# A change to a kernel

A Trainium2 kernel in raw Bass. Each change is traced through the code before it is run; then its result is given, and at the end why.

## The inputs

From the reference program:

~~~python
kernel_name = 'mk_early_fusion_embed_d2_tok_img256_r4_55a93a'
~~~

The reference program's inputs, by name, type and shape:

~~~text
x: float32 [16, 3, 96, 96]
x_txt: int32 [16, 512]
L0_tok_W: float32 [64, 768]
L0_tok_b: float32 [64]
L0_txt_W: float32 [50257, 64]
L0_attn_norm_g: float32 [64]
L0_attn_norm_b: float32 [64]
L0_attn_wq: float32 [64, 64]
L0_attn_bq: float32 [64]
L0_attn_wk: float32 [64, 64]
L0_attn_bk: float32 [64]
L0_attn_wv: float32 [64, 64]
L0_attn_bv: float32 [64]
L0_attn_w1: float32 [64, 128]
L0_attn_b1: float32 [128]
L0_attn_w2: float32 [128, 64]
L0_attn_b2: float32 [64]
L0_attn_fnorm_g: float32 [64]
L0_attn_fnorm_b: float32 [64]
L0_ffn_gate_w: float32 [64, 8]
L0_ffn_gate_b: float32 [8]
L0_ffn_w1: float32 [8, 64, 256]
L0_ffn_b1: float32 [8, 256]
L0_ffn_w2: float32 [8, 256, 64]
L0_ffn_b2: float32 [8, 64]
L1_attn_W_qkv: float32 [192, 64]
L1_attn_b_qkv: float32 [192]
L1_attn_kln_w: float32 [16, 1, 4]
L1_attn_kln_b: float32 [16, 1, 4]
L1_attn_vln_w: float32 [16, 1, 4]
L1_attn_vln_b: float32 [16, 1, 4]
L1_attn_W_proj: float32 [64, 64]
L1_attn_b_proj: float32 [64]
L1_ffn_Wr: float32 [64, 8]
L1_ffn_br: float32 [8]
L1_ffn_ln_g: float32 [8, 64]
L1_ffn_ln_b: float32 [8, 64]
L1_ffn_W1: float32 [8, 64, 256]
L1_ffn_b1: float32 [8, 256]
L1_ffn_W2: float32 [8, 256, 64]
L1_ffn_b2: float32 [8, 64]
~~~

## The kernel

This version passes the check below. Parts that the changes do not touch are left out, as marked.

~~~python
from contextlib import ExitStack
import concourse.bass as bass
from concourse import mybir
F32 = mybir.dt.float32
F32R = mybir.dt.float32r
BF16 = mybir.dt.bfloat16
I32 = mybir.dt.int32
ALU = mybir.AluOpType
ACT = mybir.ActivationFunctionType
AX = mybir.AxisListType.X
P = 128
NB, N_IMG, N_TXT, D = 16, 36, 512, 64
N = N_IMG + N_TXT
SLOTS = 5
IMG = 4
TXT = N_TXT // P
NPAD = SLOTS * P
KC = 6
E = 8
F_ATTN = 128
F_MOE = 256
J = F_MOE // P
CAP = -(-5 * NB * N // (4 * E))
ET = -(-CAP // P)
CP = ET * P
DROPPED = 1.0e6
EPS = 1e-5
SCALE = D ** -0.5
# ... lines 29 to 34 stand in the diff
UNITS = 3
XS5 = 3
HC = 4
FMAX = 3.4028234663852886e38
PER = dict(norm1a=11, norm1b=4, qk_low=3, vals=1, resid=2, norm2a=12, norm2b=5, norm3a=10, norm3b=3, gate=6, place=7,
           mixed=12, weighted=5, norm4=3, kvnorm=3, fold=3, resid2=11, norm5=5, route_a=10, route_b=6)
class Steps:
    def __init__(self, engine, sem, name, b, done=0):
        self.engine, self.sem, self.name = engine, sem, name
# ... lines 44 to 47 left out
    def sync(self):
        self.engine.wait_ge(self.sem, self.n)
# ... lines 50 to 54 left out
    def take(self, pe, banks, sem, value):
        before = {self.reader[k] for k in banks if k in self.reader}
        for s, v in before:
            pe.wait_ge(s, v)
        for k in banks:
            self.reader[k] = (sem, value)
def early_fusion_kernel(nc, i, out):
    with ExitStack() as ctx:
        def sb(name, shape, dt=F32):
            return ctx.enter_context(nc.sbuf_tensor(name, shape, dt))
        def pair(name, shape, dt=F32, depth=2):
            return [sb(f"{name}{k}", shape, dt) for k in range(depth)]
        sems = {}
        def sem(name):
            if name not in sems:
                sems[name] = ctx.enter_context(nc.semaphore(name))
            return sems[name]
        psum = ctx.enter_context(nc.psum_tensor("psum", [P, 8 * 512], F32))
        def bank(k, n=1):
            return psum[:, 512 * k:512 * (k + n)]
# ... lines 75 to 78 left out
        X = sb("X", [P, NB, SLOTS, D])
        scratch = sb("scratch", [P, 5120])
        early_x = X[:].rearrange("p b s c -> p (b s c)")
        patches = early_x[:, 0:KC * NB * N_IMG].rearrange("p (k n) -> p k n", k=KC)
        ew1 = scratch[:, 0:E * F_MOE]
        fw1 = scratch[:, E * F_MOE:2 * E * F_MOE]
# ... lines 85 to 91 left out
        split = {}
        for name, cols in (("wq", P), ("wk", P), ("wv", D), ("w1", F_ATTN), ("gw", E), ("wr", E),
                           ("ew1", E * F_MOE), ("fw1", E * F_MOE)):
            split[name] = (sb(name + "_hi", [P, cols], F32R), sb(name + "_lo", [P, cols], F32R))
        bq, bk, bv = sb("bq", [P, 1]), sb("bk", [P, 1]), sb("bv", [P, D])
        fb1 = sb("fb1", [P, E * J])
        ctr_w, ctr_b = sb("ctr_w", [P, 4 * D // HC]), sb("ctr_b", [P, 2 * D // HC])
        ak, av = sb("ak", [D + 1, D]), sb("av", [D + 1, D])
# ... lines 100 to 117 left out
        vv = pair("vv", [P, SLOTS, D])
        prob_t = sb("prob", [P, SLOTS, N])
        prob = [prob_t[:, s, :] for s in range(SLOTS)]
# ... lines 121 to 125 left out
        eq, oh1 = sb("eq", [P, SLOTS, E]), sb("oh1", [P, SLOTS, E])
        oh_b = pair("oh_b", [P, SLOTS + 1, E], BF16)
# ... lines 128 to 137 stand in the diff
            return a.unsqueeze(2).to_broadcast([a.shape[0], a.shape[1], n])
        def bs(a, k):
            return a.unsqueeze(1).to_broadcast([a.shape[0], k, a.shape[1]])
        def halves(k):
            return bank(k, 2).rearrange("p (h n) -> p h n", h=2)[:, :, 0:HALF]
        def turned(k):
            return bank(k)[:, 0:4 * D].rearrange("p (r g c) -> p r g c", r=2, g=2)
# ... lines 145 to 156 stand in the diff
        LATE = [n for n in w if n not in EARLY + MIDDLE + ["ids", "tok_w"]]
        EARLY_BY_SP = 12
        EARLY_IN, MIDDLE_IN, LATE_IN = 16 * len(EARLY), 16 * (len(MIDDLE) + 1), 16 * (len(LATE) + 1)
        B_STEPS = [(e, c) for e in range(E) for c in range(0, ET, 4)]
        NU = len(B_STEPS)
        UE = NU // E
        def piece(start, *shape):
            size = 1
# ... lines 165 to 176 left out
        part = [piece(at0 + k * RIGHT, RIGHT) for k in range(PARTS)]
# ... lines 178 to 189 left out
        pre, gel = vv[0], vv[1]
        good = rr[0]
        hl5, xs5 = hl3[0:2], (xs2[0], xs2[1], xs3[0])
        xs4 = ot
        ratio = pair("ratio", [P, SLOTS])
# ... lines 195 to 201 stand in the diff
            return bank(k, 2).rearrange("p (h n) -> p h n", h=2)[:, :, 0:RIGHT]
        def by_slot(k, n):
            return bank(k)[:, 0:SLOTS * n].rearrange("p (s n) -> p s n", s=SLOTS)
# ... lines 205 to 221 stand in the diff
            engine.wait_ge(sem("top_w"), 4)
            if b >= 1:
                engine.wait_ge(sem("mixed"), (b - 1) * PER["mixed"] + 2)
            st(engine.tensor_tensor(yg[b % 2][:], yg[b % 2][:], bc(top_w[:, b, :], D), ALU.mult))
# ... lines 226 to 262 left out
            pool.wait_ge(sem("norm2a"), NB * PER["norm2a"])
            pool.wait_ge(sem("norm2b"), NB * PER["norm2b"])
# ... lines 265 to 307 left out
        def pe_second(pe):
# ... lines 309 to 314 left out
                banks.take(pe, TOKENS, sem("kv_b"), b + 1)
                pe.wait_ge(sem("xs4"), b + 1)
                pairs_by(pe, 0, xs4[b % 2][:], w["wkv"]).then_inc(sem("kv_prod"), 1)
# ... lines 318 to 354 left out
            def route(b):
                banks.take(pe, TURN2, sem("route_a"), b * PER["route_a"] + 1)
                pe.wait_ge(sem("xs5"), 2 * (b + 1))
                for s in range(SLOTS):
                    at0 = s % 2 * ODD + s // 2 * P
                    for k in range(2):
                        last = pe.matmul(bank(1)[:, s * E:(s + 1) * E], xs5[b % XS5][:, at0:at0 + P], split["wr"][k][:], start=(k == 0), stop=(k == 1))
# ... lines 362 to 367 stand in the diff
                k = (e * J + j) * P
                for h, z in enumerate(SIDES):
                    last = two(pe, bank(2 + 2 * j + h)[:, 0:z], split["fw1"], xs5[b % XS5][:, h * ODD:h * ODD + z], slice(k, k + P))
                last.then_inc(sem("up"), 1)
            def down(n):
                b, e = unit(n)
                banks.take(pe, (6 + n % 2,), sem("weigh"), n + 1)
                for j in range(J):
                    pe.wait_ge(sem("gelu"), J * n + j + 1)
                    for h, z in enumerate(SIDES):
                        last = pe.matmul(bank(6 + n % 2)[h * D:(h + 1) * D, 0:z], w["fw2"][:, e * J + j, :], hid[(J * n + j) % (J * UNITS)][:, h, 0:z], start=(j == 0), stop=(j == J - 1))
# ... lines 379 to 399 left out
        def act_second(act):
# ... lines 401 to 420 left out
                act.wait_ge(sem("kv_b"), b + 1)
# ... lines 422 to 458 left out
            table = dict(roots4=roots4, roots_kv=roots_kv, roots5=roots5, stack4=stack4, square=square, gelu_proj=gelu_proj, stack5_even=stack5_even, stack5_odd=stack5_odd, high5=high5, copy_w8=copy_w8)
            for tick in range(-PERIOD, TICKS):
                for j in range(J):
                    if (n := moe(tick, *GELU_AT[j])) is not None:
                        gelu(n, j)
                for name, b in due(tick, ACT_AT, table):
                    table[name](b)
# ... lines 466 to 471 stand in the diff
            dve.wait_ge(sem("gap_exp"), 1)
            flat = top_w[:].rearrange("p b s -> p (b s)")
            dve.tensor_reduce(flat, gap[:].rearrange("p b s e -> p (b s) e"), AX, ALU.add).then_inc(sem("top_w"), 1)
# ... lines 475 to 478 left out
            dve.tensor_tensor(top_w[:], top_w[:], kept[:], ALU.mult).then_inc(sem("top_w"), 1)
# ... lines 480 to 512 left out
                dve.tensor_tensor(kvt[:], bank(0, 2)[:, 0:SLOTS * 2 * D].rearrange("p (s c) -> p s c", s=SLOTS), bs(w["kv_b"][:], SLOTS), ALU.add).then_inc(sem("kv_b"), 1)
# ... lines 514 to 525 left out
            def kvnorm(b):
# ... lines 527 to 529 left out
                for side in range(2):
                    ins = dve.tensor_tensor(kvn[:, :, side, 0:D].rearrange("p s (g c) -> p s g c", c=HC), groups(kvt[:, :, side * D:(side + 1) * D]),
# ... lines 532 to 536 left out
                def f(b):
                    dve.wait_ge(sem(product), b + 1)
                    dve.tensor_copy(dst, src).then_inc(sem(name), 1)
# ... lines 540 to 663 left out
            def finish(b):
                dve.wait_ge(sem("back"), b + 1)
                dve.tensor_tensor(H[:, b], H[:, b], by_slot(1, D), ALU.add).then_inc(sem("finish"), 1)
            table = dict(mixed=mixed, mixed_stats=mixed_stats, norm4=norm4, kv_b=kv_b, sum_squares=sum_squares, kvnorm_inv=kvnorm_inv, kvnorm=kvnorm, own_heads=own_heads,
# ... lines 668 to 671 left out
            for tick in range(-PERIOD, TICKS):
                if (n := moe(tick, *WEIGH_AT)) is not None:
# ... lines 674 to 679 stand in the diff
        ACT_AT = ((32, "roots4"), (90, "roots5"), (58, "roots_kv"), (96, "high5"), (101, "stack5_even"), (105, "stack5_odd"), (47, "stack4"), (52, "square"), (85, "gelu_proj"), (128, "copy_w8"))
        DVE_AT = ((16, "mixed"), (18, "mixed_stats"), (40, "norm4"), (51, "kv_b"), (55, "sum_squares"), (59, "kvnorm_inv"), (60, "kvnorm"), (64, "gram_s"), (68, "p1_s"), (72, "own_heads"),
                  (76, "add_input"), (80, "fold"), (84, "pre_bias"), (87, "resid2"), (88, "resid2_stats"), (93, "norm5"), (97, "low5"), (112, "route_logits"), (115, "route_first"),
                  (117, "route_next"), (121, "route_second"), (123, "route_shares"), (189, "finish"))
        def store_expert(sp, e):
            sp.wait_ge(sem("b_yo"), UE * (e + 1))
            sp.dma_start(expert_out[e * CP:(e + 1) * CP, :].rearrange("(p t) c -> p t c", p=P), yo[e % 2][:]).then_inc(sem(f"expert_out{e % 2}"), 16)
        @block.sync
        def _(sp):
            for n in EARLY[:EARLY_BY_SP]:
                sp.dma_start(w[n][:], i[n]).then_inc(sem("early_in"), 16)
            sp.dma_start(fw1, i["fw1"]).then_inc(sem("middle_in"), 16)
            for n in MIDDLE:
                sp.dma_start(w[n][:], i[n]).then_inc(sem("middle_in"), 16)
            sp.dma_start(ew1, i["ew1"]).then_inc(sem("late_in"), 16)
            for n in LATE:
                sp.dma_start(w[n][:], i[n]).then_inc(sem("late_in"), 16)
            sp.wait_ge(sem("zero_set"), 1)
            for e in range(E):
                sp.dma_start(slots_buf[e * CP:(e + 1) * CP, :].rearrange("(p t) c -> p t c", p=P), zeros[:].unsqueeze(1).to_broadcast([P, ET, 2 * D])).then_inc(sem("slots_zeroed"), 16)
            for k in range(4):
                sp.wait_ge(sem(f"scattered{k}"), 16 * SLOTS * NB // 4)
            for e in range(E):
# ... lines 703 to 709 stand in the diff
            store_expert(sp, E - 2)
            store_expert(sp, E - 1)
            outputs(sp)
        @block.gpsimd
# ... lines 714 to 732 stand in the diff
                pool.wait_ge(sem("norm1b"), (b + 1) * PER["norm1b"])
                pool.tensor_tensor(H[:, b], H[:, b], bs(w["fb"][:], SLOTS), ALU.add).then_inc(sem("offset"), 1)
            def low1(b):
                pool.wait_ge(sem("high1"), b + 1)
                h = hl1[b % 2]
                pool.tensor_tensor(h[:, :, D:2 * D].bitcast(F32R), xt[:], h[:, :, 0:D], ALU.subtract).then_inc(sem("low1"), 1)
            def low3(b):
# ... lines 740 to 754 stand in the diff
            for s in range(SLOTS):
                rows = P if s < TXT else N_IMG
                last = pe.transpose(bank(dst_bank, 2)[0:cols, s * P:s * P + rows], src[0:rows, s, :], ident[0:rows, 0:rows])
            return last
        def turn_pairs(pe, src, k):
            for i in range(3):
                rows, cols = (P, 2 * D) if i < 2 else (N_IMG, D)
                last = pe.transpose(bank(k)[0:cols, i * P:i * P + rows], src[0:rows, 2 * i:2 * i + cols // D, :].rearrange("p s c -> p (s c)"), ident[0:rows, 0:rows])
            return last
        def turn_some(pe, src, k, slots):
            for i, s in enumerate(slots):
                rows = P if s < TXT else N_IMG
                last = pe.transpose(bank(k)[:, i * P:i * P + rows], src[0:rows, s, :], ident[0:rows, 0:rows])
# ... lines 768 to 778 left out
        def two(pe, dst, parts, rhs, cols=slice(None)):
# ... lines 780 to 787 left out
        def _(pe):
# ... lines 789 to 806 left out
                pe.wait_ge(sem("low1"), b + 1)
                turn(pe, hl1[b % 2], 0).then_inc(sem("t1"), 1)
# ... lines 809 to 818 left out
            def v(b):
                banks.take(pe, LOW, sem("vals"), b + 1)
                pe.wait_ge(sem("xs1"), b + 1)
                tokens_by(pe, bank(7)[:, 0:SLOTS * D].rearrange("p (s c) -> p s c", s=SLOTS), xs1[b % 2], split["wv"], slice(0, D)).then_inc(sem("v_prod"), 1)
            spans = ((0, LEFT), (LEFT, N))
            def scores(b, s):
                if s == 0:
                    pe.wait_ge(sem("qk_low"), (b + 1) * PER["qk_low"])
                for h, (a, z) in enumerate(spans):
                    n = b * 2 * SLOTS + 2 * s + h
                    banks.take(pe, (SCORE[h],), sem("relu"), n + 1)
# ... lines 830 to 845 stand in the diff
                turn_back(pe, ot[b % 2], 0).then_inc(sem("o_turn"), 1)
            def t2(b):
                banks.take(pe, TURN, sem("xs2"), b + 1)
                pe.wait_ge(sem("low2"), b + 1)
                turn(pe, hl2[b % 2], 0).then_inc(sem("t2"), 1)
            def ffn1(b):
                banks.take(pe, WIDE, sem("ff"), b + 1)
                pe.wait_ge(sem("xs2"), b + 1)
                for h in range(2):
                    last = two(pe, bank(2 + h)[:, 0:HALF], split["w1"], xs2[b % 2][:, h * HALF:(h + 1) * HALF])
                last.then_inc(sem("ffn1"), 1)
            def ffn2(b):
                banks.take(pe, LOW, sem("yt"), b + 1)
                pe.wait_ge(sem("ff"), b + 1)
                for h, (a, z) in enumerate(spans):
                    last = pe.matmul(bank(7)[h * D:(h + 1) * D, 0:z - a], w["w2"][:], ff[b % 2][:, a:z], start=True, stop=True)
                last.then_inc(sem("ffn2"), 1)
            def y_turn(b):
                banks.take(pe, TURN, sem("norm2a"), b * PER["norm2a"] + 2)
                pe.wait_ge(sem("yt"), b + 1)
                turn_back(pe, yt[b % 2], 0).then_inc(sem("y_turn"), 1)
            def t3(b):
                banks.take(pe, TURN, sem("xs3"), b + 1)
                pe.wait_ge(sem("low3"), b + 1)
                turn(pe, hl3[b % 4], 0).then_inc(sem("t3"), 1)
            def gate(b):
                banks.take(pe, LOW, sem("gate"), b * PER["gate"] + 1)
                pe.wait_ge(sem("xs3"), b + 1)
                tokens_by(pe, bank(7)[:, 0:SLOTS * E].rearrange("p (s e) -> p s e", s=SLOTS), xs3[b % 2], split["gw"], slice(0, E)).then_inc(sem("gate_prod"), 1)
            def count(b):
                banks.take(pe, LOW, sem("place"), b * PER["place"] + 2)
                pe.wait_ge(sem("gate"), (b + 1) * PER["gate"])
                o, dst = oh_b[b % 2], bank(7)[:, 0:(SLOTS + 1) * E].rearrange("p (s e) -> p s e", e=E)
                last = pe.matmul(dst, tri_b[:], o[:], start=True, stop=False, skip_group_check=True)
                for s in (IMG, 0, 1, 2, 3):
                    rows = N_IMG if s == IMG else P
                    first = 0 if s == IMG else s + 1
                    if first < TXT:
                        pe.matmul(dst[:, first:TXT, :], ones_b[0:rows, :], bs(o[0:rows, s, :], TXT - first), start=False, stop=False, skip_group_check=True)
                    last = pe.matmul(dst[:, SLOTS, :], ones_b[0:rows, :], o[0:rows, s, :], start=False, stop=(s == 3), skip_group_check=True)
                last.then_inc(sem("count"), 1)
            def moe_bias(pe):
                pe.wait_ge(sem("middle_in"), MIDDLE_IN)
# ... lines 889 to 907 stand in the diff
                    pe.wait_ge(sem(f"xl_in{e % 2}"), 16 * (e // 2 + 1))
                banks.take(pe, (u % 2,), sem("b_bx"), u + 1)
                for k, t in enumerate(range(c, min(c + 4, ET))):
                    last = pe.transpose(bank(u % 2)[:, k * P:(k + 1) * P], xl[e % 2][:, t, :], ident[:])
                last.then_inc(sem("b_turn"), 1)
# ... lines 913 to 918 left out
                    two(pe, bank(2 + j)[:, 0:n], split["ew1"], bx[u % 2][:, 0:n], slice((e * J + j) * P, (e * J + j + 1) * P)).then_inc(sem(f"b_up{j}"), 1)
            def b_down(u):
# ... lines 921 to 923 left out
                for j in range(J):
                    pe.wait_ge(sem(f"b_relu{j}"), u + 1)
                    for h, (a, z) in enumerate(((0, LEFT), (LEFT, n))):
                        last = pe.matmul(bank(4 + u % 2)[h * D:(h + 1) * D, 0:z - a], w["ew2"][:, e * J + j, :], bg[u % 2][:, j, a:z], start=(j == 0), stop=(j == J - 1))
                last.then_inc(sem("b_down"), 1)
            def b_back(u):
                e, c = B_STEPS[u]
                banks.take(pe, (6 + u % 2,), sem("b_yo"), u + 1)
                pe.wait_ge(sem("b_by"), u + 1)
# ... lines 933 to 939 stand in the diff
                        f(step - lag)
            pe_second(pe)
        @block.scalar
        def _(act):
# ... lines 944 to 956 left out
                act.wait_ge(sem("norm1a"), (b + 1) * PER["norm1a"])
                if b >= 2:
                    act.wait_ge(sem("norm1b"), (b - 2) * PER["norm1b"] + 1)
                act.activation(sd1[b % 2][:, 0, :], mv1[b % 2][:, :, 1], ACT.Sqrt, bias=eps_t[:, 0:1])
                act.activation(sd1[b % 2][:, 1, :], mv1[b % 2][:, :, 1], ACT.Sqrt, bias=eps_t[:, 1:2], scale=1.0 + EPS).then_inc(sem("roots1"), 1)
            def high1(b):
                act.wait_ge(sem("norm1b"), (b + 1) * PER["norm1b"])
                if b >= 2:
                    act.wait_ge(sem("t1"), b - 1)
                act.activation(hl1[b % 2][:, :, 0:D].bitcast(F32R), xt[:], ACT.Identity).then_inc(sem("high1"), 1)
            def high2(b):
                act.wait_ge(sem("resid"), (b + 1) * PER["resid"])
                if b >= 2:
                    act.wait_ge(sem("t2"), b - 1)
                act.activation(hl2[b % 2][:, :, 0:D].bitcast(F32R), rr[b % 2][:], ACT.Identity).then_inc(sem("high2"), 1)
            def high3(b):
                act.wait_ge(sem("norm3b"), (b + 1) * PER["norm3b"])
                if b >= 4:
                    act.wait_ge(sem(f"scattered{b % 4}"), 16 * SLOTS * (b // 4))
                    act.wait_ge(sem("t3"), b - 3)
                act.activation(hl3[b % 4][:, :, 0:D].bitcast(F32R), xt3[:], ACT.Identity).then_inc(sem("high3"), 1)
            def stack1(b):
                act.wait_ge(sem("t1"), b + 1)
# ... lines 980 to 983 left out
            def q_high(b):
                act.wait_ge(sem("qk_prod"), 2 * b + 1)
                if b >= 2:
                    act.wait_ge(sem("scores"), (b - 1) * 2 * SLOTS)
                act.activation(qst[b % 2][:].rearrange("p (h n) -> p h n", h=2), halves(2), ACT.Identity, bias=bq[:]).then_inc(sem("qk_high"), 1)
            def k_high(b):
                act.wait_ge(sem("qk_prod"), 2 * b + 2)
                act.activation(kh[b % 2][:, 0:N].rearrange("p (h n) -> p h n", h=2), halves(2), ACT.Identity, bias=bk[:]).then_inc(sem("qk_high"), 1)
            def relu(b, s):
                for h, (a, z) in enumerate(((0, LEFT), (LEFT, N))):
                    act.wait_ge(sem("scores"), b * 2 * SLOTS + 2 * s + h + 1)
# ... lines 995 to 1000 stand in the diff
                    act.wait_ge(sem("o_turn"), b - 1)
                act.activation(ot[b % 2][:], bank(6)[:, 0:RIGHT], ACT.Identity).then_inc(sem("ot"), 1)
            def stack2(b):
                act.wait_ge(sem("t2"), b + 1)
                if b >= 2:
                    act.wait_ge(sem("ffn1"), b - 1)
                act.activation(xs2[b % 2][:, 0:N], bank(0, 2)[:, 0:N], ACT.Identity).then_inc(sem("xs2"), 1)
            def ffn_relu(b):
                act.wait_ge(sem("ffn1"), b + 1)
                if b >= 2:
                    act.wait_ge(sem("ffn2"), b - 1)
                act.activation(ff[b % 2][:].rearrange("p (h n) -> p h n", h=2), halves(2), ACT.Relu, bias=w["b1"][:]).then_inc(sem("ff"), 1)
            def y_copy(b):
                act.wait_ge(sem("ffn2"), b + 1)
                if b >= 2:
                    act.wait_ge(sem("y_turn"), b - 1)
# ... lines 1017 to 1022 left out
            def root2(b):
                root(b, "norm2", mv2, sd2)
            def root3(b):
                root(b, "norm3", mv3, sd3)
            def stack3(b):
                act.wait_ge(sem("t3"), b + 1)
# ... lines 1029 to 1049 stand in the diff
                e, c = B_STEPS[u]
                n = P * (min(c + 4, ET) - c)
                act.wait_ge(sem("b_turn"), u + 1)
                if u >= 2:
                    act.wait_ge(sem("b_up1"), u - 1)
                act.activation(bx[u % 2][:, 0:n], bank(u % 2)[:, 0:n], ACT.Identity).then_inc(sem("b_bx"), 1)
# ... lines 1056 to 1078 left out
        def _(dve):
            n_prep = [0]
            def step_of(ins):
                ins.then_inc(sem("prep_steps"), 1)
                n_prep[0] += 1
            def sync():
                dve.wait_ge(sem("prep_steps"), n_prep[0])
# ... lines 1086 to 1108 left out
            def split_weights(sources):
                for n, src in sources:
                    step_of(dve.tensor_copy(split[n][0][:], src))
                sync()
                for n, src in sources:
                    step_of(dve.tensor_tensor(split[n][1][:], src, split[n][0][:].bitcast(F32), ALU.subtract))
                sync()
# ... lines 1116 to 1147 stand in the diff
                if b >= 2:
                    dve.wait_ge(sem("roots1"), b - 1)
                st(dve.tensor_tensor(H[:, b, 0:TXT, :], emb[b % 2][:], w["pe"][:], ALU.add))
# ... lines 1151 to 1153 left out
            def norm1b(b):
                st = Steps(dve, sem("norm1b"), "norm1b", b)
                dve.wait_ge(sem("roots1"), b + 1)
                dve.wait_ge(sem("norm1a"), (b + 1) * PER["norm1a"])
                if b >= 1:
                    dve.wait_ge(sem("low1"), b)
# ... lines 1160 to 1179 left out
                    dve.wait_ge(sem("attend"), (b - 1) * SLOTS)
                dve.tensor_tensor(vv[b % 2][:], bank(7)[:, 0:SLOTS * D].rearrange("p (s c) -> p s c", s=SLOTS), bs(bv[:], SLOTS), ALU.add).then_inc(sem("vals"), 1)
            def resid(b):
                st = Steps(dve, sem("resid"), "resid", b)
                dve.wait_ge(sem("o_turn"), b + 1)
# ... lines 1185 to 1189 left out
                dve.wait_ge(sem("high2"), b + 1)
                h = hl2[b % 2]
                dve.tensor_tensor(h[:, :, D:2 * D].bitcast(F32R), rr[b % 2][:], h[:, :, 0:D], ALU.subtract).then_inc(sem("low2"), 1)
            def norm2a(b):
                st = Steps(dve, sem("norm2a"), "norm2a", b)
                dve.wait_ge(sem("y_turn"), b + 1)
# ... lines 1196 to 1203 left out
            def norm2b(b):
                st = Steps(dve, sem("norm2b"), "norm2b", b)
                dve.wait_ge(sem("root_norm2"), b + 1)
                dve.wait_ge(sem("norm2a"), (b + 1) * PER["norm2a"])
# ... lines 1208 to 1212 left out
                st(dve.tensor_tensor(zt[:], zt[:], bs(w["fg"][:], SLOTS), ALU.mult))
                st.sync()
                dve.wait_ge(sem("offset"), b + 1)
                st(dve.tensor_tensor(H[:, b], H[:, b], zt[:], ALU.add))
                st.close()
# ... lines 1218 to 1223 stand in the diff
                st.close()
            def norm3b(b):
                st = Steps(dve, sem("norm3b"), "norm3b", b)
                dve.wait_ge(sem("root_norm3"), b + 1)
                dve.wait_ge(sem("norm3a"), (b + 1) * PER["norm3a"])
                if b >= 1:
                    dve.wait_ge(sem("low3"), b)
# ... lines 1231 to 1236 left out
            def gate(b):
                st = Steps(dve, sem("gate"), "gate", b)
                dve.wait_ge(sem("gate_prod"), b + 1)
                if b >= 2:
                    dve.wait_ge(sem("count"), b - 1)
# ... lines 1242 to 1253 left out
            def place(b):
                st = Steps(dve, sem("place"), "place", b)
                dve.wait_ge(sem("count"), b + 1)
# ... lines 1257 to 1262 left out
                st(dve.scalar_tensor_tensor(out=pl[:], in0=ov[:], scalar=DROPPED, in1=pl[:], op0=ALU.mult, op1=ALU.add))
                st.sync()
                st(dve.tensor_tensor(pl[:], pl[:], oh_b[b % 2][:, 0:SLOTS, :], ALU.mult))
                st.sync()
                st(dve.tensor_reduce(slot_f[:, b, :], pl[:], AX, ALU.add))
                st.sync()
# ... lines 1269 to 1281 stand in the diff
                dve.wait_ge(sem("b_up1"), u + 1)
                if u >= 2:
                    dve.wait_ge(sem("b_down"), u - 1)
                dve.tensor_scalar(bg[u % 2][:, 1, 0:n], bank(3)[:, 0:n], w["eb1"][:, e * J + 1:e * J + 2], 0.0, ALU.add, ALU.max).then_inc(sem("b_relu1"), 1)
# ... lines 1286 to 1326 left out
    kv_b = np.concatenate([qkv_b[:, 1].reshape(D), qkv_b[:, 2].reshape(D)])
# ... lines 1328 to 1374 left out
~~~

## The check

Each version is built for the chip and then run in the instruction-level simulator with its race detector on. The run must end, and the outputs must be finite and agree with the reference within bounds. A version can fail by a data race, a semaphore race, a deadlock, NaN or inf, wrong values, a read of memory that it has not written, or a refusal by the build. The simulator fills memory that was never written with NaN and refuses most reads of bytes that still belong to an earlier tile.

## Change 1, to the kernel above

~~~diff
--- before.py
+++ after.py
@@ -29,6 +29,7 @@
 HALF = N // 2
 LEFT = 2 * P
 RIGHT = N - LEFT
+POS = 8
 SIDES = (RIGHT, LEFT)
 ODD = 3 * P
 PARTS = 3
@@ -128,10 +129,10 @@
         pl, ov = sb("pl", [P, SLOTS, E]), sb("ov", [P, SLOTS, E])
         def cut(start, k, shape):
             size = shape[0] * shape[1]
-            return scratch[:, start + k * size:start + (k + 1) * size].rearrange("p (a c) -> p a c", a=shape[0])
+            return early_x[:, start + k * size:start + (k + 1) * size].rearrange("p (a c) -> p a c", a=shape[0])
         xl = [cut(0, k, (ET, 2 * D)) for k in range(2)]
         yo = [cut(2 * ET * 2 * D, k, (ET, D)) for k in range(2)]
-        by = [scratch[:, 6 * ET * D + k * LEFT:6 * ET * D + (k + 1) * LEFT] for k in range(2)]
+        by = [early_x[:, 6 * ET * D + k * LEFT:6 * ET * D + (k + 1) * LEFT] for k in range(2)]
         bx = [q[:, 0:512] for q in qst]
         bg = [prob_t[:].rearrange("p s n -> p (s n)")[:, k * J * 512:(k + 1) * J * 512].rearrange("p (j n) -> p j n", j=J) for k in range(2)]
         def bc(a, n):
@@ -145,12 +146,19 @@
         def by_pairs(a):
             return a[:, 0:TXT, :].rearrange("p (g r) c -> p r g c", g=2)
         TURN, WIDE, SCORE, MIX, LOW = (0, 1), (2, 3), (4, 5), (6,), (7,)
-        LAG = dict(gather=0, norm1=1, cut1=2, qkv=3, attn=4, resid=5, ffn2=6, norm3=7, gate=8, scatter=9)
-        STEPS = NB + LAG["scatter"]
-        WEIGHTS_STEP = 9
-        def at(step, stage):
-            b = step - LAG[stage]
-            return b if 0 <= b < NB else None
+        SUB = 4
+        PERIOD = POS * SUB
+        MOE = 142
+        TICKS = (NB + 8) * PERIOD
+        FIRST_TICKS = (NB + 10) * PERIOD
+        ATTEND = ((0, 1), (2, 3), (4,))
+        def due(tick, at, names):
+            for when, name in at:
+                if name in names and (tick - when) % PERIOD == 0 and 0 <= tick - when < NB * PERIOD:
+                    yield name, (tick - when) // PERIOD
+        def moe(tick, lag, sub):
+            n, r = divmod(tick - MOE - lag * SUB - sub, SUB)
+            return n if r == 0 and 0 <= n < NB * POS else None
         block = ctx.enter_context(nc.Block())
         EARLY = [n for n in ("ident", "pe", "norm_b", "norm_g", "wq", "wk", "wv", "bq", "bk", "bv", "w1", "b1", "w2", "b2", "fg", "fb", "gw", "gb", "tri", "order", "base", "limit", "tok_b")]
         MIDDLE = ["fln_b", "fln_g", "fb1", "wkv", "kv_b", "ak", "av", "diag"]
@@ -195,7 +203,6 @@
         w8 = pair("w8_", [P, E, SLOTS])
         oh2, ex, qq = sb("oh2_", [P, SLOTS, E]), sb("ex", [P, SLOTS]), sb("qq", [P, SLOTS])
         euler = sb("euler", [P, SLOTS])
-        POS = 8
         def unit(n):
             return divmod(n, POS)
         def both(k):
@@ -205,17 +212,6 @@
         def groups(a):
             return a.rearrange("p s (g c) -> p s g c", c=HC)
         BY_DVE = 3
-        SUB = 4
-        PERIOD = POS * SUB
-        MOE = 142
-        TICKS = (NB + 8) * PERIOD
-        def due(tick, at, names):
-            for when, name in at:
-                if name in names and (tick - when) % PERIOD == 0 and 0 <= tick - when < NB * PERIOD:
-                    yield name, (tick - when) // PERIOD
-        def moe(tick, lag, sub):
-            n, r = divmod(tick - MOE - lag * SUB - sub, SUB)
-            return n if r == 0 and 0 <= n < NB * POS else None
         def weighted_scale(engine, b):
             st = Steps(engine, sem("weighted"), "weighted", b)
             engine.wait_ge(sem(f"y_in{b % 2}"), 16 * SLOTS * (b // 2 + 1))
@@ -362,6 +358,8 @@
                 last.then_inc(sem("route_prod"), 1)
             def up(n, j):
                 b, e = unit(n)
+                if n == 0 and j == 0:
+                    pe.wait_ge(sem("low_w"), 2)
                 if n % POS == 0 and j == 0:
                     pe.wait_ge(sem("xs5"), 2 * (b + 1))
                 banks.take(pe, (2 + 2 * j, 3 + 2 * j), sem("gelu"), J * n + j + 1)
@@ -466,6 +464,7 @@
         def dve_second(dve):
             for k in range(2):
                 dve.wait_ge(sem(f"expert_out{k}"), 16 * E // 2)
+            dve.wait_ge(sem("low_w"), 2)
             dve.memset(kvn[:, :, :, D:D + 1], 1.0).then_inc(sem("kvn_ones"), 1)
             dve.memset(fold_w, 0.0).then_inc(sem("kvn_ones"), 1)
             dve.wait_ge(sem("kvn_ones"), 2)
@@ -674,6 +673,14 @@
                     weigh(n)
                 for name, b in due(tick, DVE_AT, table):
                     table[name](b)
+        LATE_W, HIGH_W, LOW_W, MOE_BIAS, MOE_GAINS = 200, 288, 320, 128 + 16 * 32, 128 + 16 * 32
+        POOL_ONE = ((0, "gather_a"), (3, "gather_b"), (66, "low1"), (100, "offset"), (294, "scatter_a"), (297, "scatter_b"), (232, "low3"))
+        PE_ONE = ((128, "scores0"), (97, "t1"), (194, "ffn2"), (133, "scores1"), (166, "o_turn"), (103, "q"), (264, "t3"), (138, "scores2"), (203, "y_turn"), (268, "gate"), (109, "k"),
+                  (142, "attend_a"), (143, "scores3"), (176, "t2"), (113, "v"), (148, "scores4"), (277, "count"), (153, "attend_b"), (186, "ffn1"), (157, "attend_c"))
+        ACT_ONE = ((128, "relu0"), (97, "stack1"), (194, "y_copy"), (99, "q_high"), (133, "relu1"), (166, "high2"), (263, "stack3"), (138, "relu2"), (75, "high1"), (236, "root3"), (45, "roots1"),
+                   (143, "relu3"), (112, "k_high"), (177, "stack2"), (148, "relu4"), (213, "root2"), (250, "high3"), (158, "o_copy"), (188, "ffn_relu"))
+        DVE_ONE = ((160, "resid"), (98, "q_low"), (164, "low2"), (38, "norm1a"), (200, "norm2a"), (266, "gate"), (236, "norm3b"), (110, "k_low"), (112, "vals"), (50, "norm1b"), (212, "norm2b"),
+                   (278, "place"), (216, "norm3a"))
         DOWN_AT, GELU_AT, WEIGH_AT, SUM_AT = (1, 2), ((0, 0), (0, 1)), (2, 0), (2, 1)
         POOL_AT = ((-32, "gather_first"), (-30, "gather_rest"), (-12, "scale"), (-8, "limits"), (-4, "mask"), (44, "input_added"), (120, "second_share"))
         PE_AT = ((46, "t4"), (50, "kv"), (62, "gram"), (66, "gains_k"), (70, "gains_v"), (74, "by_q"), (78, "by_proj"), (82, "proj"), (100, "t5_even"), (104, "t5_odd"), (110, "route"), (127, "t8"), (188, "back"))
@@ -703,7 +710,7 @@
                 if e >= 2:
                     sp.wait_ge(sem("b_turn"), UE * (e - 1))
                 else:
-                    sp.wait_ge(sem("low_w"), 2)
+                    sp.wait_ge(sem("resid"), NB * PER["resid"])
                 sp.dma_start(xl[e % 2][:], slots_buf[e * CP:(e + 1) * CP, :].rearrange("(p t) c -> p t c", p=P)).then_inc(sem(f"xl_in{e % 2}"), 16)
                 if e >= 2:
                     store_expert(sp, e - 2)
@@ -714,19 +721,28 @@
         def _(pool):
             pool.dma_start(w["ids"][:], i["ids"]).then_inc(sem("ids_in"), 16)
             pool.wait_ge(sem("ids_in"), 16)
-            def gather(b):
+            def gather(b, tiles):
                 if b >= 2:
                     pool.wait_ge(sem("norm1a"), (b - 2) * PER["norm1a"] + 1)
-                for t in range(TXT):
+                for t in tiles:
                     pool.indirect_dma_start(emb[b % 2][:, t, :], None, i["table"], bass.IndirectOffsetOnAxis(w["ids"][:, b * TXT + t:b * TXT + t + 1], 0)).then_inc(sem(f"gathered{b % 2}"), 16)
-            def scatter(b):
+            def gather_a(b):
+                gather(b, (0, 1))
+            def gather_b(b):
+                gather(b, (2, 3))
+            def scatter(b, slots):
                 if b == 0:
                     pool.wait_ge(sem("slots_zeroed"), 16 * E)
                 pool.wait_ge(sem("place"), (b + 1) * PER["place"])
-                for s in range(SLOTS):
+                pool.wait_ge(sem("low3"), b + 1)
+                for s in slots:
                     rows = P if s < TXT else N_IMG
                     pool.indirect_dma_start(slots_buf, bass.IndirectOffsetOnAxis(slot_i[0:rows, b, s:s + 1], 0), hl3[b % 4][0:rows, s, :], None,
                                             bounds_check=E * CP - 1, oob_is_err=False).then_inc(sem(f"scattered{b % 4}"), 16)
+            def scatter_a(b):
+                scatter(b, (0, 1, 2))
+            def scatter_b(b):
+                scatter(b, (3, 4))
             def offset(b):
                 if b == 0:
                     pool.wait_ge(sem("prep"), 1)
@@ -740,15 +756,15 @@
                 pool.wait_ge(sem("high3"), b + 1)
                 h = hl3[b % 4]
                 pool.tensor_tensor(h[:, :, D:2 * D].bitcast(F32R), xt3[:], h[:, :, 0:D], ALU.subtract).then_inc(sem("low3"), 1)
-            for step in range(STEPS):
-                if step == WEIGHTS_STEP + 1:
-                    pool.wait_ge(sem("high_w"), 2)
-                    for name, src in (("ew1", ew1), ("fw1", fw1)):
-                        hi, lo = split[name]
-                        pool.tensor_tensor(lo[:], src, hi[:].bitcast(F32), ALU.subtract).then_inc(sem("low_w"), 1)
-                for stage, f in (("gather", gather), ("cut1", low1), ("qkv", offset), ("scatter", scatter), ("norm3", low3)):
-                    if (b := at(step, stage)) is not None:
-                        f(b)
+            table = dict(gather_a=gather_a, gather_b=gather_b, low1=low1, offset=offset, scatter_a=scatter_a, scatter_b=scatter_b, low3=low3)
+            for tick in range(FIRST_TICKS):
+                if tick == LOW_W:
+                    pool.wait_ge(sem("high_w"), 1)
+                    pool.tensor_tensor(split["ew1"][1][:], ew1, split["ew1"][0][:].bitcast(F32), ALU.subtract).then_inc(sem("low_w"), 1)
+                for name, b in due(tick, POOL_ONE, table):
+                    table[name](b)
+            pool.wait_ge(sem("high_w"), 2)
+            pool.tensor_tensor(split["fw1"][1][:], fw1, split["fw1"][0][:].bitcast(F32), ALU.subtract).then_inc(sem("low_w"), 1)
             pool_second(pool)
         banks = Banks()
         def turn(pe, src, dst_bank, cols=(2 * D)):
@@ -830,16 +846,31 @@
                     dst = bank(SCORE[h])[:, 0:z - a]
                     pe.matmul(dst, kh[b % 2][:, s * P:(s + 1) * P], qst[b % 2][:, a:z], start=True, stop=False)
                     pe.matmul(dst, kl[b % 2][:, s * P:(s + 1) * P], qst[b % 2][:, a:z], start=False, stop=True).then_inc(sem("scores"), 1)
-            def attend(b, s):
-                if b == 0 and s == 0:
-                    pe.wait_ge(sem("moe_bias"), 1)
-                if s == 0:
+            def attend(b, run):
+                if run[0] == 0:
                     banks.take(pe, MIX, sem("ot"), b + 1)
                     pe.wait_ge(sem("vals"), (b + 1) * PER["vals"])
-                pe.wait_ge(sem("relu"), b * 2 * SLOTS + 2 * s + 2)
-                for h, (a, z) in enumerate(spans):
-                    last = pe.matmul(bank(6)[h * D:(h + 1) * D, 0:z - a], vv[b % 2][:, s, :], prob[s][:, a:z], start=(s == 0), stop=(s == SLOTS - 1))
-                last.then_inc(sem("attend"), 1)
+                for s in run:
+                    pe.wait_ge(sem("relu"), b * 2 * SLOTS + 2 * s + 2)
+                    for h, (a, z) in enumerate(spans):
+                        last = pe.matmul(bank(6)[h * D:(h + 1) * D, 0:z - a], vv[b % 2][:, s, :], prob[s][:, a:z], start=(s == 0), stop=(s == SLOTS - 1))
+                    last.then_inc(sem("attend"), 1)
+            def scores0(b):
+                scores(b, 0)
+            def scores1(b):
+                scores(b, 1)
+            def scores2(b):
+                scores(b, 2)
+            def scores3(b):
+                scores(b, 3)
+            def scores4(b):
+                scores(b, 4)
+            def attend_a(b):
+                attend(b, ATTEND[0])
+            def attend_b(b):
+                attend(b, ATTEND[1])
+            def attend_c(b):
+                attend(b, ATTEND[2])
             def o_turn(b):
                 banks.take(pe, TURN, sem("resid"), b * PER["resid"] + 2)
                 pe.wait_ge(sem("ot"), b + 1)
@@ -889,19 +920,14 @@
                 for k in range(E * J):
                     last = pe.matmul(bank(6)[:, k:1 + k], fw1[0:D, k * P:(k + 1) * P], w["fln_b"][:, k // J:k // J + 1], start=True, stop=True)
                 last.then_inc(sem("moe_bias_prod"), 1)
-            for step in range(STEPS):
-                if step == LAG["attn"] - 1:
+            table = dict(t1=t1, q=q, k=k, v=v, scores0=scores0, scores1=scores1, scores2=scores2, scores3=scores3, scores4=scores4, attend_a=attend_a, attend_b=attend_b,
+                         attend_c=attend_c, o_turn=o_turn, t2=t2, ffn1=ffn1, ffn2=ffn2, y_turn=y_turn, t3=t3, gate=gate, count=count)
+            for tick in range(FIRST_TICKS):
+                if tick == MOE_BIAS:
+                    banks.take(pe, MIX, sem("moe_bias"), 1)
                     moe_bias(pe)
-                A, Q, R, Y, G = (at(step, k) for k in ("attn", "qkv", "resid", "ffn2", "gate"))
-                for s in range(SLOTS + 1):
-                    if A is not None and s < SLOTS:
-                        scores(A, s)
-                    for stage, when, f in ((Q, 0, t1), (Y, 0, ffn2), (R, 1, o_turn), (Q, 1, q), (G, 1, t3), (Y, 2, y_turn), (G, 2, gate),
-                                           (Q, 2, k), (R, 3, t2), (Q, 3, v), (G, 4, count), (R, 5, ffn1)):
-                        if when == s and stage is not None:
-                            f(stage)
-                    if A is not None and s >= 1:
-                        attend(A, s - 1)
+                for name, b in due(tick, PE_ONE, table):
+                    table[name](b)
             def b_turn(u):
                 e, c = B_STEPS[u]
                 if c == 0:
@@ -933,7 +959,7 @@
                 pe.transpose(bank(6 + u % 2)[:, 0:P], by[u % 2][:, 0:P], ident[:])
                 rows = P if c + 4 <= ET else D
                 pe.transpose(bank(6 + u % 2)[:, P:P + rows], by[u % 2][0:rows, P:2 * P], ident[0:rows, 0:rows]).then_inc(sem("b_back"), 1)
-            pe.wait_ge(sem("low_w"), 2)
+            pe.wait_ge(sem("low_w"), 1)
             for step in range(NU + 3):
                 for lag, f in ((0, b_turn), (1, b_up), (2, b_down), (3, b_back)):
                     if 0 <= step - lag < NU:
@@ -995,6 +1021,16 @@
                     if b >= 1 and h == 0:
                         act.wait_ge(sem("attend"), (b - 1) * SLOTS + s + 1)
                     act.activation(prob[s][:, a:z], bank(SCORE[h])[:, 0:z - a], ACT.Relu, scale=SCALE).then_inc(sem("relu"), 1)
+            def relu0(b):
+                relu(b, 0)
+            def relu1(b):
+                relu(b, 1)
+            def relu2(b):
+                relu(b, 2)
+            def relu3(b):
+                relu(b, 3)
+            def relu4(b):
+                relu(b, 4)
             def o_copy(b):
                 act.wait_ge(sem("attend"), (b + 1) * SLOTS)
                 if b >= 2:
@@ -1029,21 +1065,16 @@
                 if b >= 2:
                     act.wait_ge(sem("gate_prod"), b - 1)
                 act.activation(xs3[b % 2][:, 0:N], bank(0, 2)[:, 0:N], ACT.Identity).then_inc(sem("xs3"), 1)
-            for step in range(STEPS):
-                if step == WEIGHTS_STEP:
+            table = dict(relu0=relu0, relu1=relu1, relu2=relu2, relu3=relu3, relu4=relu4, stack1=stack1, y_copy=y_copy, q_high=q_high, high2=high2, stack3=stack3, high1=high1,
+                         root3=root3, roots1=roots1, k_high=k_high, stack2=stack2, root2=root2, high3=high3, o_copy=o_copy, ffn_relu=ffn_relu)
+            for tick in range(FIRST_TICKS):
+                if tick == HIGH_W:
                     act.wait_ge(sem("late_in"), LATE_IN)
                     act.activation(split["ew1"][0][:], ew1, ACT.Identity).then_inc(sem("high_w"), 1)
-                    act.wait_ge(sem("gains_in"), 1)
-                    act.activation(split["fw1"][0][:], fw1, ACT.Identity).then_inc(sem("high_w"), 1)
-                A, Q, R, Y, N3, G, N1, C1 = (at(step, k) for k in ("attn", "qkv", "resid", "ffn2", "norm3", "gate", "norm1", "cut1"))
-                for s in range(SLOTS + 1):
-                    if A is not None and s < SLOTS:
-                        relu(A, s)
-                    for stage, when, f in ((Q, 0, stack1), (Y, 0, y_copy), (Q, 0, q_high), (R, 1, high2), (G, 1, stack3), (C1, 2, high1),
-                                           (N3, 2, root3), (N1, 2, roots1), (Q, 3, k_high), (R, 3, stack2), (Y, 4, root2), (N3, 5, high3),
-                                           (A, 5, o_copy), (R, 5, ffn_relu)):
-                        if when == s and stage is not None:
-                            f(stage)
+                for name, b in due(tick, ACT_ONE, table):
+                    table[name](b)
+            act.wait_ge(sem("gains_in"), 1)
+            act.activation(split["fw1"][0][:], fw1, ACT.Identity).then_inc(sem("high_w"), 1)
             act.wait_ge(sem("place"), NB * PER["place"])
             act.activation(gap[:], gap[:], ACT.Exp).then_inc(sem("gap_exp"), 1)
             def b_stack(u):
@@ -1116,32 +1147,31 @@
             split_weights([(n, w[n][:]) for n in ("wq", "wk", "wv", "w1", "gw")])
             dve.wait_ge(sem("img_h"), 1)
             dve.engine_nop().then_inc(sem("prep"), 1)
-            def late_weights(part):
-                if part == 0:
-                    dve.wait_ge(sem("middle_in"), MIDDLE_IN)
-                    dve.wait_ge(sem("moe_bias_prod"), 1)
-                    kv = w["wkv"][:].rearrange("p (g c) -> p g c", c=HC)
-                    kb = w["kv_b"][:].rearrange("p (g c) -> p g c", c=HC)
-                    step_of(dve.tensor_reduce(ctr_w[:], kv, AX, ALU.add))
-                    step_of(dve.tensor_reduce(ctr_b[:], kb, AX, ALU.add))
-                    step_of(dve.tensor_tensor(fb1[:], bank(6)[:, 0:E * J], w["fb1"][:], ALU.add))
-                    dve.engine_nop().then_inc(sem("moe_bias"), 1)
-                    for e in range(E):
-                        cols = fw1[:, e * F_MOE:(e + 1) * F_MOE]
-                        step_of(dve.tensor_scalar(cols, cols, w["fln_g"][:, e:e + 1], None, ALU.mult))
-                    step_of(dve.tensor_tensor(ak[:], w["ak"][:], w["diag"][:], ALU.mult))
-                    step_of(dve.tensor_tensor(av[:], w["av"][:], w["diag"][:], ALU.mult))
-                    sync()
-                    step_of(dve.tensor_scalar(ctr_w[:], ctr_w[:], 1.0 / HC, None, ALU.mult))
-                    step_of(dve.tensor_scalar(ctr_b[:], ctr_b[:], 1.0 / HC, None, ALU.mult))
-                    sync()
-                    step_of(dve.tensor_tensor(kv, kv, bc(ctr_w[:], HC), ALU.subtract))
-                    step_of(dve.tensor_tensor(kb, kb, bc(ctr_b[:], HC), ALU.subtract))
-                    sync()
-                    dve.engine_nop().then_inc(sem("gains_in"), 1)
-                elif part == 1:
-                    dve.wait_ge(sem("late_in"), LATE_IN)
-                    split_weights([("wr", w["wr"][:])])
+            def late_weights():
+                dve.wait_ge(sem("middle_in"), MIDDLE_IN)
+                dve.wait_ge(sem("late_in"), LATE_IN)
+                split_weights([("wr", w["wr"][:])])
+                kv = w["wkv"][:].rearrange("p (g c) -> p g c", c=HC)
+                kb = w["kv_b"][:].rearrange("p (g c) -> p g c", c=HC)
+                step_of(dve.tensor_reduce(ctr_w[:], kv, AX, ALU.add))
+                step_of(dve.tensor_reduce(ctr_b[:, 0:2 * D // HC], kb, AX, ALU.add))
+                step_of(dve.tensor_tensor(ak[:], w["ak"][:], w["diag"][:], ALU.mult))
+                step_of(dve.tensor_tensor(av[:], w["av"][:], w["diag"][:], ALU.mult))
+                sync()
+                step_of(dve.tensor_scalar(ctr_w[:], ctr_w[:], 1.0 / HC, None, ALU.mult))
+                step_of(dve.tensor_scalar(ctr_b[:, 0:2 * D // HC], ctr_b[:, 0:2 * D // HC], 1.0 / HC, None, ALU.mult))
+                sync()
+                step_of(dve.tensor_tensor(kv, kv, bc(ctr_w[:], HC), ALU.subtract))
+                step_of(dve.tensor_tensor(kb, kb, bc(ctr_b[:, 0:2 * D // HC], HC), ALU.subtract))
+                sync()
+            def moe_gains():
+                dve.wait_ge(sem("moe_bias_prod"), 1)
+                dve.tensor_tensor(fb1[:], bank(6)[:, 0:E * J], w["fb1"][:], ALU.add).then_inc(sem("moe_bias"), 1)
+                for e in range(E):
+                    cols = fw1[:, e * F_MOE:(e + 1) * F_MOE]
+                    step_of(dve.tensor_scalar(cols, cols, w["fln_g"][:, e:e + 1], None, ALU.mult))
+                sync()
+                dve.engine_nop().then_inc(sem("gains_in"), 1)
             def norm1a(b):
                 st = Steps(dve, sem("norm1a"), "norm1a", b)
                 dve.wait_ge(sem(f"gathered{b % 2}"), 16 * TXT * (b // 2 + 1))
@@ -1218,6 +1248,7 @@
                 st.sync()
             def norm3a(b):
                 st = Steps(dve, sem("norm3a"), "norm3a", b)
+                dve.wait_ge(sem("norm2b"), (b + 1) * PER["norm2b"])
                 if b >= 2:
                     dve.wait_ge(sem("root_norm3"), b - 1)
                 norm_stats(dve, st, H[:, b], mv3[b % 2])
@@ -1269,13 +1300,15 @@
                 st(dve.tensor_copy(slot_i[:, b, :], slot_f[:, b, :]))
                 st.close()
                 st.sync()
-            for step in range(STEPS):
-                late_weights(step - 3)
-                N1, Q, R, Y, N3, G = (at(step, k) for k in ("norm1", "qkv", "resid", "ffn2", "norm3", "gate"))
-                for stage, f in ((R, resid), (Q, q_low), (R, low2), (N1, norm1a), (Y, norm2a), (G, gate), (N3, norm3b), (Q, k_low), (Q, vals),
-                                 (N1, norm1b), (Y, norm2b), (G, place), (Y, norm3a)):
-                    if stage is not None:
-                        f(stage)
+            table = dict(resid=resid, q_low=q_low, low2=low2, norm1a=norm1a, norm2a=norm2a, gate=gate, norm3b=norm3b, k_low=k_low, vals=vals, norm1b=norm1b, norm2b=norm2b,
+                         place=place, norm3a=norm3a)
+            for tick in range(FIRST_TICKS):
+                if tick == LATE_W:
+                    late_weights()
+                if tick == MOE_GAINS:
+                    moe_gains()
+                for name, b in due(tick, DVE_ONE, table):
+                    table[name](b)
             def b_relu1(u):
                 e, c = B_STEPS[u]
                 n = P * (min(c + 4, ET) - c)
~~~

### Trace

1. Hunks in order.
 - `POS` becomes a module constant.
 - `xl`, `yo`, `by` move from `scratch` to `early_x`, the memory of `X`.
 - `LAG`/`at` give way to `due`/`moe` ticks, `FIRST_TICKS`, `ATTEND`.
 - `up` gains a wait on `low_w` 2 at n=0; `dve_second` gains the same wait.
 - New tables `POOL_ONE`, `PE_ONE`, `ACT_ONE`, `DVE_ONE`.
 - SP's first two `xl` loads wait on `resid` instead of `low_w`.
 - Pool: gather and scatter split in two; `low3` wait added; weight subtraction split.
 - PE: attend grouped; `moe_bias` at tick 640 with a MIX take; `low_w` wait drops to 1.
 - ACT: tick loop; fw1 high part after the loop.
 - DVE: `late_weights` whole at 200, `moe_gains` at 640, `norm3a` waits on `norm2b`.

2. Size of the moved buffers. CAP = ceil(43840/32) = 1370, ET = 11. xl0 is 0..1408, xl1 1408..2816, yo 2816..4224, by 4224..4736. `X` has 16*5*64 = 5120 columns. All fit and stay disjoint.

3. Can xl, yo or by overwrite a live `X`? SP first passes `sp.wait_ge(sem(f"scattered{k}"), 16 * SLOTS * NB // 4)`: 320 for each k, so all 16 batches have been scattered. Then `resid` NB*2 = 32 is added. `place(15)` precedes the last scatter, and DVE order puts all resid calls before it. yo and by are written only from results of b_turn, which waits `xl_in`. Phase one is therefore covered. A second-phase use of `X` would be in left-out lines; nothing printed shows one.

4. Is `scratch` released too early? fw1 and ew1 are no longer overwritten by xl. ACT reads fw1 after `gains_in`; pool reads it after `high_w` 2 and increments `low_w` to 2. DVE's memsets come after `low_w` 2. The definitions of `piece` and most second-phase waits are left out; the printed memsets close.

5. Do all ticks fire? The latest is scatter_b: 297+15*32 = 777, below 26*32 = 832. copy of `due` limits tick-when to 512, giving b = 0..15 exactly. `HIGH_W` 288 on ACT precedes `LOW_W` 320 on pool. Tables contain every name: PE has 20 entries, with scores0..4 and three attends; ACT has 19; DVE 13; pool 7.

6. Does DVE order change for shared temporaries? Modulo 32: resid 0, q_low 2, low2 4, norm1a 6, norm2a 8, gate 10, norm3b 12, k_low 14, vals 16, norm1b 18, norm2b 20, place 22, norm3a 24. Batch lags by division: 5,3,5,1,6,8,7,3,3,1,6,8,6. The old list has the same order and lags. norm3a(b) at 216 waits norm2b(b) at 212, earlier on the same queue, so it is satisfiable and orders the read of `H[:, b]`.

7. Deadlock in the first chain? Some consumers carry smaller ticks than producers: q 103, q_high 99, q_low 98. ACT before q_high(b) holds stack1 97 and y_copy(b-3) at 98, needing t1 97 and ffn2 98 on PE, both before q. DVE before q_low(b) holds resid(b-2) at 96, needing o_turn(b-2) at 102 on PE, still before 103. k at 109 takes WIDE after the q readers. No loop.

8. TURN banks, modulo 32: t1 1, o_turn 6, t3 8, y_turn 11, t2 16. y_turn needs stack3 (ACT 7); ACT before it has q_high 3, relu1 5 and high2 6. high2 needs resid, which needs o_turn 6. All PE work involved is at or before 8, so y_turn at 11 is reached. t2 needs norm2a (DVE 8), preceded by low2 and norm1a, and itself needing y_turn 11. That closes.

9. Bank 7, modulo 32: ffn2 2, gate 12, v 17, count 21. v waits on gate's first DVE step, whose queue predecessors need y_turn 11. count waits on vals (DVE 16), after k_low 14, which needs k_high (ACT 16) and k (PE 13). norm3b 12 needs root3 (ACT 12), whose norm3a ran a period before. place needs count 21; the next ffn2 at 34 needs place's second step. No cycle.

10. Attend and relu: attend_a at 142 needs relu1 133, attend_b at 153 needs relu3 143, attend_c at 157 needs relu4 148. relu(b,s) waits attend `(b-1)*5+s+1`, on PE at 142..157 minus 32, earlier. For b=15 attend_c is at 637, o_copy at 638.

11. Pool: low1(b) at 66 waits high1 at 75; low3(b-5) at 72 waits high3(b-5) at 90; low1(b+1) at 98 still precedes its waiter norm1b(b+2) at 114. scatter_b(b) at 297 follows low3(b+2) at 296, a different `hl3[b % 4]` slot. high3(b) waits for all five scatters of b-4. gather halves each wait norm1a(b-2), so `gathered` cannot mix batches: 64, then 128.

12. moe_bias: PE tick 640 takes MIX after `ot` 16, then the matmuls write bank 6. DVE at 640 waits `moe_bias_prod`, reads bank 6, increments `moe_bias`. PE ticks below 640 need no DVE item after 640. b_back takes bank 6 behind `moe_bias` 1. DVE scales fw1 after `moe_bias_prod`, so raw fw1 is what PE read; `sync()` precedes `gains_in`.

13. Are `wkv`, `wr`, `ak` ordered for PE now that it waits only `low_w` 1 early? late_weights ends each stage with `sync()` before DVE goes on, and `moe_bias` comes later on DVE. PE waits that in b_back before pe_second. fb1 carries its own increment and is covered by the same wait. `split["ew1"]` high and low are complete at `low_w` 1; fw1 parts at `low_w` 2 in `up(0, 0)`.

14. Is `wait_ge(low_w, 1)` meetable by another increment? Pool waits `high_w` 2 before the second subtraction. The Trainium skill's GPSIMD page says cores may run ahead, but completion joins all eight; the two increments come from one queue in turn, separated by many instructions and waits.

15. Weighing: the riskiest new access is SP's write of `xl` into `early_x`, closed by the scattered counts and `resid` 32 for phase one. Residual doubt lies in left-out second-phase users of `X` and scratch pieces. No fault was found in printed lines, so a pass is forecast.

Verdict before the run: it passes the check (chance of passing: 80 in 100).

### Result

The version passed the check.

## Why change 1 passed

A near version failed with a data race:

~~~text
RaceCondition: Single-core race (core 0)
WRITE(scratch) without proper synchronization with prior op READ(scratch) which is Pool instruction #200, but this WRITE is only synchronized with Pool instructions through #187.
Prior Instruction I-918 :  PL TensorTensor wait:S[high_w]>=2 out=[dt.float32r@fw1_lo_set:[[2048, 128], [1, 2048]]] in=[dt.float32@scratch_set+2048:[[5120, 128], [1, 2048]], dt.float32@fw1_hi_set:[[2048, 128], [1, 2048]]] op=AluOpType.subtract  update:S[low_w]++1
Current Instruction I-12328 : DVE Memset wait:S[expert_out1]>=64 out=[dt.float32@scratch_set+3568:[[5120, 128], [65, 10]]] mode=Const constant=1065353216  update:S[kvn_ones]++1
~~~

From that version to this one:

~~~diff
--- before.py
+++ after.py
@@ -465,4 +465,5 @@
             for k in range(2):
                 dve.wait_ge(sem(f"expert_out{k}"), 16 * E // 2)
+            dve.wait_ge(sem("low_w"), 2)
             dve.memset(kvn[:, :, :, D:D + 1], 1.0).then_inc(sem("kvn_ones"), 1)
             dve.memset(fold_w, 0.0).then_inc(sem("kvn_ones"), 1)
~~~

The pass rests on the second phase reusing `scratch` only after phase one has finished reading it.

In the earlier kernel, SP's first `xl` loads waited on `low_w` 2. Any `expert_out` completion therefore came after Pool's last read of fw1. The change makes SP wait on `resid` and PE wait on `low_w` 1, so the expert pass can run to its end while Pool still subtracts fw1. `expert_out` no longer vouches for that read.

The added `dve.wait_ge(sem("low_w"), 2)` restores the order ahead of both memsets. Pool increments `low_w` the second time on the fw1 subtraction itself.

The near version lacks only that line. Its message pairs Pool's I-918, which reads scratch from 2048 for 2048 columns, with DVE's I-12328. That memset writes ten columns from 3568 in steps of 65, and the first nine, up to 4088, lie inside fw1. DVE was synchronized with Pool only through #187, while the read is #200.

The deciding rule, from the message, is that a write must be ordered after an earlier read of the same bytes. The Trainium skill's architecture overview says that engines synchronize only through semaphores.

The trace in hindsight. The forecast was right. Step 4 decided it: "the printed memsets close", through `low_w` 2, is the order that the near version lacks. It did not work out the overlap at 3568. Step 15 calls the `xl` write the riskiest access, while the near run fails at the kvn memset.

Step 9 is loose in "whose norm3a ran a period before": norm3a(b) is at 216 and root3(b) at 236, which is 20 ticks and not a full period of 32. By the division of step 6 norm3a(b) falls in the preceding period, so the conclusion stands.

Steps 3 and 4 rested on left-out lines for the second-phase users of `X` and the pieces of `scratch`. The result settles both doubts for the simulator; the chip was not run.

To carry over. When a change moves or weakens a wait that used to precede a whole phase, list each later write that reuses the memory read before it, and check that a wait still orders that write after the last read.
